# A change to a kernel

A Trainium2 kernel in raw Bass. Each change is traced through the code before it is run; then its result is given, and at the end why.

## The inputs

From the reference program:

~~~python
kernel_name = 'mk_prb_d1_jaxref_r4_d2ff12'
_drawn_inputs = setup_inputs
def setup_inputs(seed: int=0):
    np.random.seed(seed)
    _w = jnp.asarray
    def _L0_attn_setup():
        import jax, jax.numpy as jnp
        import numpy as np
        B, S, E, H = (2, 512, 256, 16)
        D = E // H
        NEG_INF = -1e+30
        def alibi_slopes(n_head):
            return jnp.asarray([2.0 ** (-8.0 * (i + 1) / n_head) for i in range(n_head)], dtype=jnp.float32)
        key = jax.random.key(seed)
        ks = jax.random.split(key, 5)
        scale = 0.02
        return {'x': jax.random.normal(ks[0], (B, S, E), dtype=jnp.float32), 'W_kqv': jax.random.normal(ks[1], (E, 3 * E), dtype=jnp.float32) * scale, 'b_kqv': jnp.zeros((3 * E,), dtype=jnp.float32), 'W_proj': jax.random.normal(ks[2], (E, E), dtype=jnp.float32) * scale, 'b_proj': jnp.zeros((E,), dtype=jnp.float32), 'slopes': alibi_slopes(H)}
    _L0_attn_in = _L0_attn_setup()
    def _L0_ffn_setup():
        import jax, jax.numpy as jnp
        import numpy as np
        key = jax.random.key(seed)
        k0, k1, k2, k3 = jax.random.split(key, 4)
        B, S, D, F, E = (8, 512, 256, 512, 8)
        x = jax.random.normal(k0, (B, S, D), dtype=jnp.float32)
        Wg = jax.random.normal(k1, (D, E), dtype=jnp.float32) * 0.02
        W1 = jax.random.normal(k2, (E, D, F), dtype=jnp.float32) * 0.02
        W2 = jax.random.normal(k3, (E, F, D), dtype=jnp.float32) * 0.02
        return {'x': x, 'Wg': Wg, 'W1': W1, 'W2': W2}
    _L0_ffn_in = _L0_ffn_setup()
    _d = {'L0_attn_x': _L0_attn_in['x'], 'L0_attn_W_kqv': _L0_attn_in['W_kqv'], 'L0_attn_b_kqv': _L0_attn_in['b_kqv'], 'L0_attn_W_proj': _L0_attn_in['W_proj'], 'L0_attn_b_proj': _L0_attn_in['b_proj'], 'L0_attn_slopes': _L0_attn_in['slopes'], 'L0_ffn_Wg': _L0_ffn_in['Wg'], 'L0_ffn_W1': _L0_ffn_in['W1'], 'L0_ffn_W2': _L0_ffn_in['W2']}
    _x0 = _d['L0_attn_x']
    _d['L0_attn_x'] = jax.random.normal(jax.random.fold_in(jax.random.key(seed), 1), (8, 512, 256), dtype=_x0.dtype)
    del _x0
    return _d
def setup_inputs(seed=0):
    import zlib
    import numpy as np
    out = dict(_drawn_inputs(seed))
    spreads = {'L0_attn_b_kqv': (0.0, 0.278), 'L0_attn_b_proj': (0.0, 0.1)}
    factors = {'L0_ffn_Wg': 4.0, 'L0_ffn_W1': 3.803, 'L0_ffn_W2': 3.721, 'L0_attn_slopes': 2.909}
    for name, (base, spread) in spreads.items():
        noise = np.random.default_rng([zlib.crc32(name.encode()), seed]).standard_normal(out[name].shape)
        drawn = base * np.exp(spread * noise) if base else spread * noise
        out[name] = jnp.asarray(drawn.astype(out[name].dtype))
    for name, factor in factors.items():
        out[name] = (out[name] * factor).astype(out[name].dtype)
    return out
~~~

## The kernel

This version passes the check below. Parts that the changes do not touch are left out, as marked.

~~~python
from contextlib import ExitStack
import concourse.bass as bass
from concourse import mybir
F32, F16, BF16 = mybir.dt.float32, mybir.dt.float16, mybir.dt.bfloat16
I32, U32 = mybir.dt.int32, mybir.dt.uint32
U8 = mybir.dt.uint8
ALU = mybir.AluOpType
ACT = mybir.ActivationFunctionType
AX = mybir.AxisListType.X
P = 128
B, S, E, H, D = 8, 512, 256, 16, 16
T = B * S
NT = T // P
TB = S // P
EC = E // P
X, FF = 8, 512
# ... lines 17 to 28 left out
HG = 4
NG = H // HG
# ... lines 31 to 39 left out
HALF = 64
R_DATA = 3
BLOCKS = 3
ROWS = BLOCKS * D
# ... lines 44 to 46 left out
FARS = HALF - R_FREE
FAR = -(-S // (FARS + 1))
MID = 256
VW = D + 1
ROW = 2 * E + 4
BITS = 30
ROUTED = 4
SCATTERS = [(5, 2), (5, 3), (6, 0), (6, 1), (6, 2), (6, 3), (7, 0), (7, 1)]
# ... lines 55 to 61 stand in the diff
NU = len(UNITS)
PARTS = [(e, (i,), ts) for i in range(2) for ts in ((0,), (1, 3)) for e in range(2)] + [(e, (0, 1), (2,)) for e in range(2)]
NSJ = len(PARTS)
SLOTS_ROW = NSJ * NG
LEAD = 10
EARLY_C = {1: 0, 3: 1}
EARLY = len(EARLY_C) + TB
# ... lines 69 to 75 stand in the diff
TOTAL_AT = {at_slot(n, u + 5): it for it, (n, u) in enumerate(STEPS)}
TAKE_AT = {at_slot(n, u + 6): it for it, (n, u) in enumerate(STEPS)}
assert 2 * len(STEPS) == BITS
UNITS_BY = lambda n, u: min((n * SLOTS_ROW + u + LEAD) // 2, NU * NG * (B - 1))
UNITS_AT = lambda n, u: range(UNITS_BY(n, u) if n + u else 0, UNITS_BY(n, u + 1))
TURN = SLOTS_ROW - LEAD + 1
PROJECT = {(2, 7): 0, (2, 9): 1, (3, 4): 2, (3, 7): 3}
RESIDUAL = {(2, 8): 0, (3, 0): 1, (3, 5): 2, (3, 8): 3}
PROJECT_LAST = {(2, 9): 0, (3, 1): 1, (3, 4): 2, (3, 6): 3}
# ... lines 85 to 92 stand in the diff
    qk_d = [nc.dram_tensor(f"{n}_parts", [B, 2, r, NP * S], F16, kind="Internal").ap() for n, r in (("k", ROWS), ("q", QROWS))]
    xa_d = nc.dram_tensor("x_plus_attention", [T, E], F32, kind="Internal").ap()
    ws_d = nc.dram_tensor("expert_parts", [X, P, 2, 2, 1024], F16, kind="Internal").ap()
    xs_d = nc.dram_tensor("sorted_rows", [TILES * P, ROW], F16, kind="Internal").ap()
    xs_words = xs_d.bitcast(I32)
    out_rows = out.rearrange("b s e -> (b s) e")
    xa_t = xa_d.rearrange("(b t p) e -> b p t e", p=P, t=TB)
    with ExitStack() as ctx:
        sb_at = {}
        def sb(name, shape, dt):
            sb_at[name] = -(-nc.sbuf_base // 32) * 32
            return ctx.enter_context(nc.sbuf_tensor(name, shape, dt))
        def sem(name):
            return ctx.enter_context(nc.semaphore(name))
        def sems(name, n=2):
            return [sem(f"{name}{i}") for i in range(n)]
        ps = ctx.enter_context(nc.psum_tensor("ps", [P, 8, 512], F32))
        bank = [ps[:, i, :] for i in range(8)]
        id16 = sb("id16", [P, P], F16)
        idf = sb("idf", [P, P], F32)
# ... lines 113 to 118 left out
        id64 = sb("id64", [P, HALF], BF16)
# ... lines 120 to 124 left out
        x_last = tables[:, 0:TB * E].rearrange("p (t e) -> p t e", t=TB)
        iot = sb("iot", [P, TILES * X], I32)
        w_h = sb("w_h", [P, EC, 3 * E + X], F16)
        w_l = sb("w_l", [P, EC, 3 * E + X], F16)
# ... lines 129 to 134 left out
        qs = sb("qs", [P, 2, NP, S], F16)
        w2_low = sb("w2_low", [P, X, 1024], F16)
        ks = sb("ks", [P, 2, NP, S], F16)
        pr_all = sb("pr_all", [P, 8, W_ALL], F32)
# ... lines 139 to 149 stand in the diff
        w_low = sb("w_low", [P, 2, 512], F16)
        lg = sb("lg", [P, NT, X], F32)
# ... lines 152 to 161 left out
        found = sb("found", [P, 1], I32)
# ... lines 163 to 169 left out
        pos = sb("pos", [P, NT], I32)
        ecmp = sb("ecmp", [P, TILES, X], F32)
# ... lines 172 to 183 stand in the diff
            n = n_bytes // 4
            v = flat[:, at[0]:at[0] + n]
# ... lines 186 to 189 left out
        xin = [cut(4096, F32, "p (t e) -> p t e", t=TB) for _ in range(3)]
        xn = cut(4096, F32, "p (t e) -> p t e", t=TB)
        xt = [cut(4096, F16, "p (a k n) -> p a k n", a=2, k=EC) for _ in range(2)]
        pt = [[cut(2048, F16, "p (s n) -> p s n", s=2) for _ in range(4)] for _ in range(2)]
# ... lines 194 to 196 left out
        token = sb("token", [P, 8, 2], I32)
        bst = sb("bst", [P, TB, 6], F32)
        mv = sb("mv", [P, TB, 2], F32)
        std = sb("std", [P, TB], F32)
        rstd = sb("rstd", [P, TB], F32)
# ... lines 202 to 214 left out
        const_made = sem("const_made")
        pool_step = sem("pool_step")
        w_in, b_in, sl_in, cst_in = sem("w_in"), sem("b_in"), sem("sl_in"), sem("cst_in")
        x0_high, wl_made = sem("x0_high"), sem("wl_made")
        dve_step = sem("dve_step")
        act_step = sem("act_step")
        w_split = sem("w_split")
        x_in, x_free = sems("x_in", 3), sem("x_free")
        stats = sem("stats")
        std_made = sem("std_made")
        xn_made, xw_made = sem("xn_made"), sem("xw_made")
        t_made, t_used = sem("t_made"), sem("t_used")
        qk_made, hi_made, lo_made = sem("qk_made"), sem("hi_made"), sem("lo_made")
        parts_out = [sems(f"parts_out{p}_", 4) for p in range(2)]
        v_made, v_used = sem("v_made"), sem("v_used")
        we_in, we_hi, we_lo, we_out = sems("we_in"), sem("we_hi"), sem("we_lo"), sems("we_out")
        sl_made, al_made, rows_in = sem("sl_made"), sem("al_made"), sems("rows_in", 3)
        lg_made, exp8, pr_made = sem("lg_made"), sem("exp8"), sem("pr_made")
        grp_in = [sems(f"grp_in{p}_", NG) for p in range(2)]
        xr_in, xa_out = sem("xr_in"), sem("xa_out")
# ... lines 235 to 241 stand in the diff
        masks_made = sem("masks_made")
        pos_made, scattered, list_init, w1_in, w2_in = sem("pos_made"), sems("scattered", X), sem("list_init"), sem("w1_in"), sem("w2_in")
        xs_in, xT_in, h_made, hg_made, hh_made, hl_made, o_made, ob_made = (
            sems("xs_in", SLOTS), sems("xT_in", SLOTS), sem("h_made"), sem("hg_made"), sem("hh_made"),
# ... lines 246 to 257 stand in the diff
        def after(eng, signal, value):
            if not isinstance(value, int) or value > 0:
                eng.wait_ge(signal, value)
        def wait_apart(eng, signal, value):
            eng.wait_ge(signal, value)
            eng.sem_inc(apart, 1)
        def score_bank(v):
# ... lines 265 to 270 stand in the diff
        def halves(st, rows):
            return [st[HALF * e + rows.start:HALF * e + rows.stop] for e in range(2)]
# ... lines 273 to 275 left out
        def shift_half(eng, n, e):
            for r in range(2):
                row = HALF * e + R_SHIFT + r
                eng.dma_start(qs[row:row + 1, n % 2].rearrange("p c (t q) -> p (c t) q", q=P),
                              cc[NP * TB * e:NP * TB * (e + 1), r, :]).then_inc(c_in[n % 2], 16)
        @block.sync
        def _(sp):
            sp.dma_start(xin[0], x_t[0]).then_inc(x_in[0], 16)
            sp.dma_start(wk_f[:, :, 0:3 * E], w_kqv.rearrange("(k p) c -> p k c", p=P)).then_inc(w_in, 16)
            sp.dma_start(wk_f[:, :, 3 * E:], wg.rearrange("(k p) c -> p k c", p=P)).then_inc(w_in, 16)
            for c in range(4):
                sp.dma_start(bqk[:, c:c + 1], b_kqv[c * P:(c + 1) * P].rearrange("(h d) -> d h", d=D),
                             allow_slow_non_contiguous=True).then_inc(b_in, 16)
            sp.dma_start(sl[0:3, 0, :], slopes.partition_broadcast(3)).then_inc(sl_in, 16)
            sp.dma_start(wp[:, :, :], w_proj.rearrange("(i p) n -> p i n", p=P)).then_inc(cst_in, 16)
# ... lines 291 to 293 left out
            def alibi_rows():
                sp.wait_ge(al_made, NP)
                for p in range(2):
                    sp.dma_start(qs[HALF:HALF + 3, p], qs[0:3, 1]).then_inc(rows_in[1], 16)
# ... lines 298 to 314 left out
            for n in range(B):
                if n == 1:
                    sp.wait_ge(const_made, 9)
                    sp.dma_start(qk_d[1][:, :, ROWS:QROWS, :].rearrange("b a r m -> (b a) (r m)"),
                                 empty[0:2 * B, 0:S][:, None, :].broadcast_to([2 * B, 2 * NP, S])).then_inc(zrows_in, 16)
# ... lines 320 to 337 left out
            def load_quarter(q):
                x_, a_, j = q // 2 % X, q // (2 * X), q % 2
                after(sp, we_lo, q - 1)
# ... lines 341 to 350 left out
                    sp.dma_start(ws_d[x_, :, part, a_, j * 512:(j + 1) * 512], wq_part[j][part]).then_inc(we_out[j], 16)
            def shift_rows(n):
# ... lines 353 to 366 stand in the diff
            sp.wait_ge(v_made, NT)
# ... lines 368 to 374 left out
            for n in range(B):
                for g in range(NG):
# ... lines 377 to 382 left out
                        shift_rows(n + 1)
# ... lines 384 to 398 stand in the diff
                        load_x(n)
# ... lines 400 to 407 stand in the diff
                        for j in range(2):
# ... lines 409 to 414 left out
            sp.wait_ge(y_made, NG * B - 1)
# ... lines 416 to 444 left out
        def _(pool):
            step = [0]
            def mark(ins):
                step[0] += 1
                ins.then_inc(pool_step, 1)
                pool.wait_ge(pool_step, step[0])
# ... lines 451 to 489 left out
            for p in range(2):
                pool.memset(vt[:, 4 * p:4 * p + 4].rearrange("p b t h w -> p (b t h) w")[:, :, D:VW], 1.0).then_inc(const_made, 1)
# ... lines 492 to 495 left out
            def empty_list(part):
                n_ = TILES // FILLS
                pool.dma_start(xs_words.rearrange("(s p) c -> p s c", p=P)[:, part * n_:(part + 1) * n_, :],
                               empty[:, :].bitcast(I32)[:, None, :].broadcast_to([P, n_, ROW // 2])).then_inc(list_init, 16)
# ... lines 500 to 526 left out
            def constant_rows(e):
                def constants(dst, src):
                    n = dst.shape[0]
                    pool.dma_start(dst, c_rows[src][:, None, :].broadcast_to([n, dst.shape[1], S])).then_inc(rows_in[0], 16)
                r0 = HALF * e
# ... lines 532 to 539 left out
            def slope_rows(e):
                for c in range(0, NP, 2):
                    pool.tensor_copy(qs[0:3, e, c:c + 2], sl[0:3, 6, :].rearrange("p (c e) -> p e c", e=2)[:, e, c:c + 2, None]
                                     .broadcast_to([3, 2, S])).then_inc(al_made, 1)
# ... lines 544 to 559 left out
            mark(pool.iota(xnp[:, :, 2 * E:2 * E + 2].bitcast(I32).rearrange("p t a -> p (t a)"), pattern=[[P, NT]], base=0,
# ... lines 561 to 571 left out
            def expert_low(q):
                j = q % 2
                pool.wait_ge(we_hi, q + 1)
# ... lines 575 to 587 stand in the diff
                else:
                    pool.wait_ge(x_last_in, 16)
                rows = xr[:, :, :] if n < B - 1 else x_last
                for t in range(TB):
                    last = pool.tensor_tensor(rows[:, t, :], rows[:, t, :], xb[:, :], ALU.add)
                last.then_inc(xr_made, 1)
            def scatter(t):
                pool.indirect_dma_start(out=xs_words, out_offset=bass.IndirectOffsetOnAxis(ap=pos[:, t:t + 1].bitcast(U32), axis=0),
                                        in_=xnp[:, t, :].bitcast(I32), in_offset=None).then_inc(scattered[t // PER_EXPERT], 16)
# ... lines 597 to 601 left out
            for n in range(B):
                for g in range(NG):
                    G = NG * n + g
                    hg = HG * (g % 2)
# ... lines 606 to 608 left out
                    for i in range(2):
                        pool.wait_ge(exp_made, NSJ * G + 4 * (i + 1))
                        h0 = hg + 2 * i
                        if n < MASKED:
                            for h in (h0, h0 + 1):
                                causal(pr_all[:, h, 0:2 * S].rearrange("p (t q) -> p t q", q=S)[:, :, 0:P], 2)
                            causal(pr_all[:, h0:h0 + 2, W_AT[3]:W_AT[3] + P], 2)
                        if i == 0 and n < X - 1:
                            expert_low(NQ * (n + 1) + g)
# ... lines 618 to 627 stand in the diff
                        pool.wait_ge(xb_made, 1)
                        add_bias(0)
                    elif n > 1 and g == 0:
# ... lines 631 to 647 left out
            pool.wait_ge(y_made, NG * B)
# ... lines 649 to 664 left out
        def _(act):
# ... lines 666 to 668 left out
            def take_rows(n):
                act.wait_ge(t_made, n + 1)
                after(act, v_made, 4 * (n - 1))
                act.activation(xt[n % 2][:, 0].rearrange("p k n -> p (k n)"), bank[0].bitcast(F16), ACT.Copy).then_inc(t_used, 1)
# ... lines 673 to 679 left out
            act.activation(xnp[:, 0:TB, 0:E], xn, ACT.Copy).then_inc(x0_high, 1)
            act.wait_ge(w_in, 32)
            for k in range(EC):
                act.activation(w_h[:, k, 0:2 * E].rearrange("p (c d h) -> p c d h", d=D, h=8),
                               wk_f[:, k, 0:2 * E].rearrange("p (c h d) -> p c d h", d=D, h=8),
                               ACT.Copy, scale=WQ).then_inc(w_split, 1)
            act.activation(w_h[:, :, 2 * E:], wk_f[:, :, 2 * E:], ACT.Copy, scale=WS).then_inc(w_split, 1)
# ... lines 687 to 689 left out
            act.activation(bqk[:, :], bqk[:, :], ACT.Copy, scale=WQ).then_inc(act_step, 1)
# ... lines 691 to 693 left out
            for n in range(B):
                def hi(c):
                    act.wait_ge(qk_made, 4 * n + c + 1)
                    after(act, parts_out[n % 2][c], 32 * (n // 2))
                    act.activation(pt[n % 2][c][:, 0, :], bank[2 + c], ACT.Identity, bias=bqk[:, c:c + 1]).then_inc(hi_made, 1)
# ... lines 699 to 707 left out
                for t in range(TB):
                    act.wait_ge(v_made, 4 * n + t + 1)
                    vb = bank[6 + t % 2]
                    act.activation(vt[:, n, t, :, 0:D], vb[:, 0:E].rearrange("p (h d) -> p h d", h=H), ACT.Copy, scale=1.0 / WS)
                    act.activation(lg[:, 4 * n + t, :], vb[:, E:E + X], ACT.Copy, scale=1.0 / WS).then_inc(v_used, 1)
            act.wait_ge(lg_made, 1)
            act.activation(pe8[:, :, :], lg[:, :, :], ACT.Exp).then_inc(exp8, 1)
            def expert_high(q):
                j = q % 2
                act.wait_ge(we_in[j], 16 * (q // 2 + 1))
                after(act, we_out[j], 32 * min(q // 2, X) + 16 * max(q // 2 - X, 0))
                act.activation(high_part(q), wq[j], ACT.Copy, scale=WS)
# ... lines 720 to 727 stand in the diff
                    shift_half(act, 0, 1)
                expert_high(q)
            for n in range(B):
                for g in range(NG):
                    G = NG * n + g
                    after(act, y_made, G - 1)
                    for k, (e, cs, ts) in enumerate(PARTS):
                        v = NSJ * G + k
                        src, c0, h0 = score_bank(v), W_AT[ts[0]], HG * (g % 2) + e + 2 * cs[0]
                        if len(cs) == 2:
                            src, dst = src.rearrange("p (c n) -> p c n", c=2), pr_all[:, h0:h0 + 3:2, c0:c0 + S // 2]
                        else:
# ... lines 740 to 756 stand in the diff
            def cross(s):
                q = s % HID
                act.wait_ge(h_made, s + 1)
                after(act, hl_made, s - HID + 1)
                act.activation(hg[:, q, :].rearrange("p (f n) -> p f n", f=FC), hidden(s)[:, :, 1, :],
                               ACT.Copy).then_inc(cross_out, 1)
            def gelu(s):
                q = s % HID
                act.wait_ge(h_summed, s + 1)
                act.activation(hg[:, q, :], hg[:, q, :], ACT.Gelu, scale=1.0 / WS).then_inc(hg_made, 1)
            def high(s):
                q = s % HID
                act.wait_ge(hg_made, s + 1)
                after(act, o_made, s - HID + 1)
                act.activation(hh[:, q, 0, :], hg[:, q, :], ACT.Copy).then_inc(hh_made, 1)
# ... lines 772 to 782 left out
        def _(dve):
            step = [0]
            def mark(ins):
                step[0] += 1
                ins.then_inc(dve_step, 1)
                dve.wait_ge(dve_step, step[0])
# ... lines 789 to 810 left out
            dve.tensor_tensor(xnp[:, 0:TB, E:2 * E], xn, xnp[:, 0:TB, 0:E], ALU.subtract).then_inc(xw_made, 1)
# ... lines 812 to 819 left out
            def take_low(n):
                dve.wait_ge(t_made, n + 1)
                after(dve, v_made, 4 * (n - 1))
                dve.tensor_copy(xt[n % 2][:, 1].rearrange("p k n -> p (k n)"), bank[1].bitcast(F16)).then_inc(t_used, 1)
            take_low(0)
            dve.wait_ge(w_split, 3)
            dve.scalar_tensor_tensor(out=w_l[:, :, 2 * E:], in0=wk_f[:, :, 2 * E:], scalar=WS, in1=w_h[:, :, 2 * E:],
                                     op0=ALU.mult, op1=ALU.subtract).then_inc(wl_made, 1)
# ... lines 828 to 875 left out
            bc = lambda ap: ap[:, :, None].broadcast_to([P, NT, X])
# ... lines 877 to 879 left out
            dve.memset(bank[6], 0.0).then_inc(y_zero, 1)
            dve.wait_ge(bias_made, 1)
            dve.tensor_tensor(xb[:, :], bank[7][:, 0:E], xb[:, :], ALU.add).then_inc(xb_made, 1)
            def make_shift(n1):
# ... lines 884 to 886 left out
                v = bank[7][0:HALF, 256:256 + P]
# ... lines 888 to 907 stand in the diff
                dve.tensor_tensor(xr[:, t, :], src, xr[:, t, :], ALU.add).then_inc(xadd_made, 1)
# ... lines 909 to 913 left out
            mark(dve.reciprocal(r32[:, 2, :], r32[:, 1, :]))
            mark(dve.tensor_tensor(pr[:, :, :].rearrange("p e t -> p t e"), pe8[:, :, :], bc(r32[:, 2, :]), ALU.mult))
            dve.sem_inc(pr_made, 1)
            def turn_back():
                dve.wait_ge(prt_made, 1)
                mark(dve.tensor_copy(prt, bank[7][:, 0:256]))
            def bisect_count(it):
                mark(dve.tensor_tensor(cand[:, :].bitcast(U32), thr[:, :].bitcast(U32).broadcast_to([P, 3]), bits[:, it, :],
# ... lines 922 to 998 left out
            def list_experts():
                dve.wait_ge(list_init, 16 * FILLS)
                TT(ecmp[:, :, :], r8[:, 4, :][:, None, :].broadcast_to([P, TILES, X]), sno[:, :, :], ALU.is_le)
                mark(dve.tensor_reduce(eidf[:, :], ecmp[:, :, :], AX, ALU.add))
            def pack_experts():
                mark(dve.tensor_scalar(eidf[:, :], eidf[:, :], float(X - 1), None, ALU.min))
                groups = lambda ap: ap.rearrange("p (a s) -> p a s", s=SLOTS)
                TT(groups(eidf[:, :]), groups(eidf[:, :]), place[:, None, :].broadcast_to([P, TILES // SLOTS, SLOTS]),
                   ALU.mult)
# ... lines 1008 to 1017 left out
            for n in range(B):
                for g in range(NG):
                    for k in range(NSJ):
                        u = NSJ * g + k
                        for m in UNITS_AT(n, u):
# ... lines 1023 to 1030 stand in the diff
                        if (n, g, k) == (0, 0, 1):
                            turn_back()
# ... lines 1033 to 1047 left out
            def combine(s, k, q):
                dve.wait_ge(o_made, s + 1)
                dve.wait_ge(xg_in[q], k * 16 + 16)
                after(dve, ob_out[q], k * 16)
# ... lines 1052 to 1059 stand in the diff
                v = x_last[:, 2 * j:2 * j + 2, :]
                dve.tensor_tensor(v, bank[7 - 2 * j].rearrange("p (t e) -> p t e", t=2), v, ALU.add).then_inc(xadd_made, 2)
# ... lines 1062 to 1071 left out
        def _(pe):
            pe.wait_ge(const_made, 3)
            def six(out, lhs, rhs):
                terms = [(0, 0), (0, 1), (1, 0)]
                for k in range(EC):
                    for j, (a_, b_) in enumerate(terms):
                        last = pe.matmul(out, lhs(a_, k), rhs(b_, k), start=(k == 0 and j == 0),
                                         stop=(k == EC - 1 and j == 2))
# ... lines 1080 to 1091 left out
            pe.wait_ge(wl_made, 4 * EC)
# ... lines 1093 to 1126 left out
            for n in range(B):
# ... lines 1128 to 1137 left out
                if n == 0:
                    pe.wait_ge(wl_made, 4 * EC + 1)
# ... lines 1140 to 1151 left out
            pe.wait_ge(y_zero, 1)
            def scores(n, g, k):
# ... lines 1154 to 1160 left out
                elif v >= V_LAST + len(LAST_BANKS):
                    pe.wait_ge(exp_made, v - len(LAST_BANKS) + 1)
                dst, c0 = score_bank(v), 0
                masked = n >= MASKED
                if masked:
                    apart_ = {0: 1, 1: 6, 2: 4}[ts[0]]
                    blocks = dst.rearrange("p (a n) -> p a n", n=HALF)
                    n_b = len(ts) * len(cs)
                    for h in range(2):
                        diag = blocks[:, h:h + apart_ * (n_b - 1) + 1:apart_, :]
                        pe.matmul(diag, late64[rows, h, :], id64[rows, None, :].broadcast_to([HALF, n_b, HALF]),
                                  start=(h == 0), stop=False, skip_group_check=True)
                for i in cs:
                    for t in ts:
                        w = S - t * P
                        last = pe.matmul(dst[:, c0:c0 + w], ks[rows, p, 2 * g + i, t * P:(t + 1) * P], qs[rows, p, 2 * g + i, t * P:S],
                                         start=not masked, stop=True, skip_group_check=True)
                        c0 += w
                last.then_inc(s_made, 1)
            def with_v(G, blocks):
                n, g = G // NG, G % NG
                for t in blocks:
                    if t == 0:
                        if n < MASKED:
# ... lines 1185 to 1205 stand in the diff
                    last.then_inc(pj_made, 1)
            def total(it):
                pe.wait_ge(cnt_made, it + 1)
                pe.matmul(bank[7][:, 384:387], own[:, :], cnt1[:, :], start=True, stop=True).then_inc(tot_made, 1)
            def over_limit():
                pe.wait_ge(cnt_made, BITS // 2 + 1)
                pe.matmul(bank[7][:, 384:384 + X], ones[:, :], cnt[:, :], start=True, stop=True).then_inc(tot_made, 1)
            def turn_chances():
                pe.wait_ge(pr_made, 1)
                v = pr[:, :, :].rearrange("p e t -> p (e t)").rearrange("p (m b) -> p m b", b=2)
                for b in range(2):
                    last = pe.transpose(bank[7][:, b * P:(b + 1) * P], v[:, :, b], idf[:, :])
                last.then_inc(prt_made, 1)
            def turn_limits():
                pe.wait_ge(thr_made, 1)
                pe.transpose(bank[7][:, 0:P], thr[:, 0:1].broadcast_to([P, P]), idf[:, :]).then_inc(prt_made, 1)
# ... lines 1222 to 1234 left out
            for n in range(B):
                for g in range(NG):
                    G = NG * n + g
                    for k in range(NSJ):
# ... lines 1239 to 1241 left out
                        if n > 0 and u == 0:
                            pe.wait_ge(c_made, n + 1)
                            after(pe, xadd_made, TB * (n - 1))
# ... lines 1245 to 1248 left out
                        if n < B - 1 and u == TURN:
                            after(pe, xadd_made, TB * n - 2)
# ... lines 1251 to 1259 left out
                            over_limit()
                        if (n, g, k) == (ROUTED, 0, 8):
# ... lines 1262 to 1270 stand in the diff
                            after(pe, xadd_made, TB * (n - 1) + t)
                            if g == 3 and n < B - 1:
# ... lines 1273 to 1275 left out
                            elif t == 0 and n < ROUTED:
                                pe.wait_ge(tot_read, len([a for a in STEPS if a < (n, 2 * NSJ)]))
                            project(n - 1, t, (0, 1), bank[7][:, 0:E])
# ... lines 1279 to 1286 left out
            def weights(bytes_, first, n):
                return bytes_[:, bass.ds(first, 2 * n)].bitcast(F16)
            def find_up(s):
                for f in range(FC):
                    for k in range(EC):
# ... lines 1292 to 1297 left out
            def up(s, e):
                q8 = s % SLOTS
                pe.wait_ge(xT_in[q8], s // SLOTS * 16 + 16)
                after(pe, h_summed, s - PAIRS + 1)
                for f in range(FC):
                    both, own_ = hidden(s)[:, f, :, :], hidden(s)[:, f, 0, :]
                    for k in range(EC):
                        hi, lo = (weights(w1_b, e * W1_STEP + w1_at(f, k, a_), P) for a_ in range(2))
                        pe.matmul(both, hi, xT[:, q8, k::EC, :], start=(k == 0), stop=(k == EC - 1), skip_group_check=True)
                        last = pe.matmul(own_, lo, xT[:, q8, k, :], start=False, stop=(k == EC - 1), skip_group_check=True)
                last.then_inc(h_made, 1)
            def down(s, e):
                q, out = s % HID, bank[OUT_BANKS[s % len(OUT_BANKS)]]
                pe.wait_ge(hl_made, s + 1)
                after(pe, ob_made, s - len(OUT_BANKS) + 1)
# ... lines 1313 to 1315 left out
                                         weights(w2_b[b_], e * W2_STEP + w2_at(f), E),
                                         start=(f == 0 and j == 0), stop=(f == FC - 1 and j == 2))
# ... lines 1318 to 1344 stand in the diff
            find_down(0)
            pe.wait_ge(we_hi, NQ * X)
# ... lines 1347 to 1372 left out
~~~

## The check

Each version is built for the chip and then run in the instruction-level simulator with its race detector on. The run must end, and the outputs must be finite and agree with the reference within bounds. A version can fail by a data race, a semaphore race, a deadlock, NaN or inf, wrong values, a read of memory that it has not written, or a refusal by the build. The simulator fills memory that was never written with NaN and refuses most reads of bytes that still belong to an earlier tile. The race detector takes semaphore waits and drains, with what follows from them, as order. Queue order serves between TensorE's matmuls and transposes, except in the row-tile case below; on another engine it does not order a compute instruction's write after an earlier compute instruction's read, whatever the distance. It also counts as data races, when nothing orders them, two engines on one PSUM bank and 32-partition quadrant, reads included; two matmuls from different row tiles of one tiling mode into one bank and quadrant; and two Pool instructions in which different Q7 cores both read or both write the same 16 partitions, the cores being counted from each operand's start partition. A wait on an engine's compute instruction covers its earlier compute instructions. Most reads of SBUF or PSUM bytes last written under another tensor's name are refused, padding included.

## Change 1, to the kernel above

~~~diff
--- before.py
+++ after.py
@@ -55,7 +55,6 @@
 PER_EXPERT = NT // X
 FILLS = 10
 FILLS_FIRST = 5
-TURNED = 5 * NG + 2
 HALVES = 3
 NO_TOKEN = 1 << 20
 UNITS = [((0, 3),), ((1, 3),), ((0, 2), (0, 0)), ((1, 2), (1, 0)), ((0, 1), (1, 1))]
@@ -69,7 +68,7 @@
 MASKED = 6
 SELECTS = 7
 V_LAST = SLOTS_ROW * (B - 1)
-LAST_BANKS = (4, 5, 0, 1, 2, 3)
+LAST_BANKS = (4, 5, 0, 1)
 STEPS = [(0, u) for u in (1, 8, 15, 22, 29, 36)] + [(n, u) for n in range(1, ROUTED) for u in (2, 8, 14)]
 at_slot = lambda n, u: (n + u // SLOTS_ROW, u % SLOTS_ROW // NSJ, u % NSJ)
 COUNT_AT = {at_slot(n, u): it for it, (n, u) in enumerate(STEPS)}
@@ -85,8 +84,21 @@
 RESIDUAL_LAST = {(3, 0): 0, (3, 3): 1, (3, 5): 2, (3, 8): 3}
 W_AT = (0, 512, 1024, 896)
 W_ALL = 1280
-PIECES_AT = {3: (0,), 6: (1, 2, 3)}
-PIECES_LAST = {5: (0,), 7: (1, 2, 3)}
+GROUPS = NG * B
+AWAY = GROUPS - 5
+def values_at():
+    pieces, copies, turns, scales, pairs, packs = ({} for _ in range(6))
+    for y in range(GROUPS - 1):
+        own_, next_ = NSJ * (y + 1), NSJ * (y + 2)
+        first, second, copy, turn, scale, pair, pack = {
+            GROUPS - 3: (4, 6, 8, 10, 10, 12, 13),
+            GROUPS - 2: (3, 5, 7, 9, 9, 0, 0)}.get(y, (6, 8, 10, 12, 13, 14, 15))
+        pieces[own_ + first], pieces[own_ + second] = (y, (0,)), (y, (1, 2, 3))
+        copies[own_ + copy], turns[own_ + turn], scales[own_ + scale] = y, y, y
+        if y % 2:
+            pairs[own_ + pair], packs[own_ + pack] = y // 2, y // 2
+    return pieces, copies, turns, scales, pairs, packs
+PIECES_AT, COPY_AT, TURN_AT, SCALE_AT, PAIR_AT, PACK_AT = values_at()
 NQ = 4
 def layer(nc, x, w_kqv, b_kqv, w_proj, b_proj, slopes, wg, w1, w2, out):
     x_t = x.rearrange("b (t p) e -> b p t e", p=P)
@@ -139,11 +151,10 @@
         vt = sb("vt", [P, B, TB, H, VW], F32)
         xnp = sb("xnp", [P, NT, ROW], F16)
         ysb = sb("ysb", [P, 2, S], F32)
-        yt = sb("yt", [P, S // 32, 32], F32)
         rec = sb("rec", [P, S // 32], F32)
-        rec_wide = sb("rec_wide", [P, S], F32)
-        yn_all = sb("yn", [P, 2 + HALVES, S], F32)
-        yn, yp = yn_all[:, 0:2], yn_all[:, 2:]
+        yqp = sb("yqp", [P, 1 + HALVES, S], F32)
+        yq = yqp[:, 0].rearrange("p (t a h d) -> p t a h d", t=TB, a=2, d=D)
+        yp = yqp[:, 1:]
         xr = sb("xr", [P, TB, E], F32)
         mx = sb("mx", [P, 2, 2, NP, TB], F32)
         cc = sb("cc", [HALF, 2, P], F16)
@@ -172,12 +183,11 @@
         eidf = sb("eidf", [P, TILES], F32)
         place = sb("place", [P, SLOTS], F32)
         codes = sb("codes", [P, TILES // SLOTS], I32)
-        posi = rec_wide[:, :].bitcast(I32)
-        wp_wide = rec_wide[:, :].rearrange("p (g n) -> p g n", g=2)
+        posi = ysb[:, 1, :].bitcast(I32)
         c_rows = ysb[:, 0, :].bitcast(F16)[:, 0:S]
         K_POS, K_ONES = slice(0, 3), slice(32, 34)
         K_FAR, Q_FAR = slice(64, 64 + FARS), slice(96, 96 + FARS)
-        wk_f = yn_all[:, :, :].rearrange("p a b -> p (a b)")[:, 0:EC * (3 * E + X)].rearrange("p (k c) -> p k c", k=EC)
+        wk_f = yqp[:, :, :].rearrange("p a b -> p (a b)")[:, 0:EC * (3 * E + X)].rearrange("p (k c) -> p k c", k=EC)
         flat = pr_all[:, :, :].rearrange("p a b -> p (a b)")
         at = [0]
         def cut(n_bytes, dt, pattern=None, **dims):
@@ -235,7 +245,8 @@
         sm_made, max_made = sem("sm_made"), sem("max_made")
         ct_made, c_made, c_in = sem("ct_made"), sem("c_made"), sems("c_in")
         s_made, exp_made, sel_made = sem("s_made"), sem("exp_made"), sem("sel_made")
-        y_zero, y_made, y_copied, y_normal = sem("y_zero"), sem("y_made"), sem("y_copied"), sem("y_normal")
+        y_zero, y_made, y_copied = sem("y_zero"), sem("y_made"), sem("y_copied")
+        y_turned, y_scaled, pair_made, yp_made, yp_last = sem("y_turned"), sem("y_scaled"), sem("pair_made"), sem("yp_made"), sem("yp_last")
         pj_made, xadd_made = sem("pj_made"), sem("xadd_made")
         cnt_made, tot_made = sem("cnt_made"), sem("tot_made")
         rt_dve, rt_pe = sem("rt_dve"), sem("rt_pe")
@@ -246,12 +257,11 @@
             sem("hl_made"), sem("o_made"), sem("ob_made"))
         cross_out, h_summed = sem("cross_out"), sem("h_summed")
         xg_in, ob_out = sems("xg_in", SLOTS), sems("ob_out", SLOTS)
-        rec_made = sem("rec_made")
         consts = sem("consts")
         apart = sem("apart")
         zrows_in, bias_made, xb_made = sem("zrows_in"), sem("bias_made"), sem("xb_made")
-        yp_in, xr_made = sems("yp_in", NG), sem("xr_made")
-        x_last_in, wide_zero, wide_in = sem("x_last_in"), sem("wide_zero"), sem("wide_in")
+        xr_made = sem("xr_made")
+        x_last_in = sem("x_last_in")
         marks_read, tot_read = sem("marks_read"), sem("tot_read")
         prt_made, thr_made = sem("prt_made"), sem("thr_made")
         block = ctx.enter_context(nc.Block(no_gpsimd_drain=True))
@@ -265,6 +275,12 @@
             if v < V_LAST:
                 return bank[4 + v % 2]
             return bank[LAST_BANKS[(v - V_LAST) % len(LAST_BANKS)]]
+        def y_bank(y):
+            return bank[6] if y < AWAY or y == GROUPS - 1 else bank[2]
+        def pair_bank(m, late=False):
+            if m == GROUPS // 2 - 1:
+                return bank[6] if late else bank[4]
+            return bank[6] if 2 * m + 1 < AWAY else bank[3]
         def hidden(s):
             b = HID_BANKS[s % PAIRS]
             return ps[:, b:b + 2, :].rearrange("p b (f j n) -> p (b f) j n", f=FC // 2, j=2)
@@ -353,14 +369,6 @@
                 sp.wait_ge(c_made, n + 1)
                 for e in range(2 if n else 1):
                     shift_half(sp, n, e)
-            def pack(G):
-                half, r0 = G // 2, HALF * (G % 2)
-                sp.wait_ge(y_normal, G + 1)
-                if half >= HALVES:
-                    sp.wait_ge(pj_made, TB * ((half - HALVES) // 2 + 1))
-                for j in range(HG):
-                    sp.dma_start(yp[r0 + D * j:r0 + D * (j + 1), half % HALVES, :], yn[32 * j:32 * j + D, G % 2, :]
-                                 ).then_inc(yp_in[G % NG], 16)
             def store_sum(n):
                 sp.wait_ge(xadd_made, TB * (n + 1))
                 sp.dma_start(xa_t[n], xr[:, :, :]).then_inc(xa_out, 16)
@@ -384,15 +392,6 @@
                     if (n, g) == (B - 2, 1):
                         sp.wait_ge(pos_made, 2)
                         sp.dma_start(x_last, x_t[B - 1]).then_inc(x_last_in, 16)
-                    if (n, g) == (B - 1, 0):
-                        sp.wait_ge(wide_zero, 1)
-                        for j in range(HG):
-                            sp.dma_start(wp_wide[32 * j:32 * j + D], w_proj.rearrange("(g j d) n -> j d g n", g=NG, j=HG)[j, :, 2:4, :]
-                                         ).then_inc(wide_in, 16)
-                    if (n, g) in ((B - 1, 2), (B - 1, 3)):
-                        pack(NG * n + g - 2)
-                    elif g == 3:
-                        pack(NG * n)
                     if g == 3 and 0 < n < B - 1:
                         store_sum(n - 1)
                         sp.wait_ge(xa_out, 16 * n)
@@ -400,8 +399,6 @@
                     if n < B - 2:
                         sp.wait_ge(s_made, NSJ * (NG * n + g + 1))
                         load_group(n + 2, g)
-                    if NG * n + g >= 2 and g != 2 and (n, g) != (B - 1, NG - 1):
-                        pack(NG * n + g - 2)
                     if (n, g) >= (ROUTED + 2, 0):
                         x_ = NG * (n - ROUTED - 2) + g
                         sp.wait_ge(scattered[x_], 16 * PER_EXPERT)
@@ -575,13 +572,6 @@
                 for half in (slice(0, 256), slice(256, 512)):
                     last = pool.tensor_tensor(wq_part[j][1][:, half], wq[j][:, half], high_part(q)[:, half], ALU.subtract)
                 last.then_inc(we_lo, 1)
-            def normalise(G):
-                pool.wait_ge(rec_made, G + 1)
-                if G >= 2:
-                    pool.wait_ge(yp_in[(G - 2) % NG], 16 * HG * ((G - 2) // NG + 1))
-                for half in (slice(0, S // 2), slice(S // 2, S)):
-                    last = pool.tensor_tensor(yn[:, G % 2, half], ysb[:, G % 2, half], rec_wide[:, half], ALU.mult)
-                last.then_inc(y_normal, 1)
             def add_bias(n):
                 if n < B - 1:
                     pool.wait_ge(xr_in, 16 * (n + 1))
@@ -618,10 +608,6 @@
                     if n < MASKED:
                         pool.wait_ge(exp_made, NSJ * (G + 1))
                         causal(pr_all[:, hg:hg + HG, W_AT[2]:W_AT[2] + P], HG)
-                    if 2 <= G < TURNED + 2:
-                        normalise(G - 2)
-                    if G == TURNED + 2:
-                        pool.memset(wp_wide, 0.0).then_inc(wide_zero, 1)
                     if (n, g) == (B - 1, 2):
                         add_bias(B - 1)
                     if n == 0 and g == 1:
@@ -720,8 +706,13 @@
                 act.activation(wq[j], wq[j], ACT.Copy, scale=WS).then_inc(we_hi, 1)
             def copy_y(G):
                 act.wait_ge(y_made, G + 1)
-                after(act, y_normal, G - 1)
+                after(act, y_turned, G - 1)
                 act.activation(ysb[:, G % 2, :], bank[6], ACT.Copy).then_inc(y_copied, 1)
+            def copy_pair(m, cols):
+                act.wait_ge(pair_made, m + 1)
+                if m >= HALVES:
+                    act.wait_ge(pj_made, TB * ((m - HALVES) // 2 + 1))
+                act.activation(yp[:, m % HALVES, cols], pair_bank(m)[:, cols], ACT.Copy).then_inc(yp_made, 1)
             for q in range(NQ):
                 if q == 2:
                     act.wait_ge(c_made, 1)
@@ -740,17 +731,20 @@
                             dst = pr_all[:, h0, c0:c0 + S]
                         act.wait_ge(s_made, v + 1)
                         act.activation(dst, src, ACT.Exp, scale=SCORE).then_inc(exp_made, 1)
-                        if k == (8 if n < B - 1 else 9) and G >= 1:
-                            copy_y(G - 1)
+                        if v in COPY_AT:
+                            copy_y(COPY_AT[v])
+                        if v in PACK_AT:
+                            copy_pair(PACK_AT[v], slice(0, S))
                         if (n, g, k) in ((B - 1, 0, 0), (B - 1, 3, 2)):
                             xs_ = slice(0, X - 1) if g == 0 else slice(X - 1, X)
                             for j in range(2):
                                 act.wait_ge(we_out[j], 32 * X + 16 * xs_.stop)
                             act.dma_start(w2_low[:, xs_], ws_d[xs_, :, 1, 1, :].rearrange("x p w -> p x w")).then_inc(w2_in, 16)
-                        if k == 5 and n < X - 1:
+                        if k == 7 and n < X - 1:
                             expert_high(NQ * (n + 1) + g)
             copy_y(NG * B - 1)
             act.activation(std[:, 0:1], epst[:, 0:1], ACT.Gelu).then_inc(act_step, 1)
+            copy_pair(GROUPS // 2 - 1, slice(0, S // 2))
             for j in range(2):
                 act.wait_ge(xadd_made, TB * (B - 1) + 2 * j + 2)
                 act.dma_start(xa_t[B - 1][:, 2 * j:2 * j + 2], x_last[:, 2 * j:2 * j + 2]).then_inc(xa_out, 16)
@@ -888,20 +882,15 @@
                 mark(dve.tensor_scalar(cc[:, 0, :], v, -1.0 / SHIFT, None, ALU.mult))
                 dve.scalar_tensor_tensor(out=cc[:, 1, :], in0=v, scalar=-1.0 / SHIFT, in1=cc[:, 0, :],
                                          op0=ALU.mult, op1=ALU.subtract).then_inc(c_made, 1)
-            def invert(G):
-                dve.wait_ge(y_copied, G + 1)
-                if G >= TURNED:
-                    dve.wait_ge(y_normal, G)
-                mark(dve.transpose(yt[:, :, :].rearrange("p b c -> p (b c)"), ysb[:, G % 2, :]))
-                mark(dve.reciprocal(rec[:, :], yt[:, :, D]))
-                if G >= TURNED:
-                    mark(dve.tensor_tensor(yt[:, :, 0:D], yt[:, :, 0:D], rec[:, :, None].broadcast_to([P, S // 32, D]), ALU.mult))
-                    dve.wait_ge(yp_in[(G - 2) % NG], 16 * HG * ((G - 2) // NG + 1))
-                    dve.transpose(yn[:, G % 2, :], yt[:, :, :].rearrange("p b c -> p (b c)")).then_inc(y_normal, 1)
-                    return
-                after(dve, y_normal, G)
-                dve.transpose(rec_wide[:, :], rec[:, :, None].broadcast_to([P, S // 32, 32])
-                              ).then_inc(rec_made, 1)
+            def scale(y):
+                dve.wait_ge(y_turned, y + 1)
+                v = y_bank(y).rearrange("p (a b) -> p a b", b=32)
+                mark(dve.reciprocal(rec[:, :], v[:, :, D]))
+                if y % 2 == 0:
+                    after(dve, pair_made, y // 2)
+                heads = v.rearrange("p (t h) b -> p t h b", t=TB)[:, :, :, 0:D]
+                dve.tensor_tensor(yq[:, :, y % 2], heads, rec[:, :].rearrange("p (t h) -> p t h", t=TB)[:, :, :, None]
+                                  .broadcast_to([P, TB, HG, D]), ALU.mult).then_inc(y_scaled, 1)
             def residual(n, t, src):
                 dve.wait_ge(xr_made, n + 1)
                 dve.wait_ge(pj_made, TB * n + t + 1)
@@ -1023,8 +1012,8 @@
                             row_max(1 + m // (NU * NG), m // NU % NG, m % NU)
                         if n < B - 1 and u == TURN + 1:
                             make_shift(n + 1)
-                        if k == 2 and NG * n + g >= 2:
-                            invert(NG * n + g - 2)
+                        if SLOTS_ROW * n + u in SCALE_AT:
+                            scale(SCALE_AT[SLOTS_ROW * n + u])
                         sums = RESIDUAL if n < B - 1 else RESIDUAL_LAST
                         if n > 0 and (g, k) in sums:
                             residual(n - 1, sums[g, k], bank[7][:, 0:E])
@@ -1052,8 +1041,9 @@
                 dve.scalar_tensor_tensor(out=ob[:, q, :], in0=bank[OUT_BANKS[q % len(OUT_BANKS)]][:, 0:E],
                                          scalar=token[:, q, 1:2].bitcast(F32), in1=xg[:, q, :],
                                          op0=ALU.mult, op1=ALU.add).then_inc(ob_made, 1)
-            invert(NG * B - 2)
-            invert(NG * B - 1)
+            scale(GROUPS - 1)
+            dve.wait_ge(pair_made, GROUPS // 2)
+            dve.tensor_copy(yp[:, (GROUPS // 2 - 1) % HALVES, S // 2:], pair_bank(GROUPS // 2 - 1, True)[:, S // 2:]).then_inc(yp_last, 1)
             dve.wait_ge(xr_made, B)
             for j in range(2):
                 dve.wait_ge(pj_made, TB * (B - 1) + 2 * j + 2)
@@ -1185,21 +1175,39 @@
                             pe.wait_ge(sel_made, SELECTS * (G + 1))
                         else:
                             pe.wait_ge(exp_made, NSJ * (G + 1))
-                        after(pe, y_copied, G)
+                        if G > AWAY:
+                            pe.wait_ge(y_copied, G)
+                        elif G % 2 == 0:
+                            after(pe, yp_made, G // 2)
+                        else:
+                            pe.wait_ge(y_scaled, G)
                     for h in range(HG):
                         last = pe.matmul(bank[6][32 * h:32 * h + VW, t * P:S], vt[:, n, t, g * HG + h, :],
                                          pr_all[:, HG * (g % 2) + h, W_AT[t]:W_AT[t] + S - t * P], start=(t == 0),
                                          stop=(t == TB - 1), skip_group_check=True)
                 if t == TB - 1:
                     last.then_inc(y_made, 1)
+            def turn_y(y):
+                pe.wait_ge(y_copied, y + 1)
+                after(pe, y_scaled, y)
+                for t in range(TB):
+                    last = pe.transpose(y_bank(y)[:, t * P:(t + 1) * P], ysb[:, y % 2, t * P:(t + 1) * P], idf[:, :])
+                last.then_inc(y_turned, 1)
+            def turn_pair(m):
+                pe.wait_ge(y_scaled, 2 * m + 2)
+                after(pe, yp_made, m)
+                for t in range(TB):
+                    last = pe.transpose(pair_bank(m, t >= TB // 2)[:, t * P:(t + 1) * P], yqp[:, 0, t * P:(t + 1) * P], idf[:, :])
+                last.then_inc(pair_made, 1)
             def turn_max(n1):
                 pe.wait_ge(max_made, NU * NG * (n1 + 1))
                 pe.transpose(bank[7][0:HALF, 256:256 + P], mx[:, n1 % 2].rearrange("p e c t -> p (e c t)"),
                              idf[:, :]).then_inc(ct_made, 1)
             def project(n, t, halves_, dst, begin=True):
                 for i in halves_:
-                    for g in (2 * i, 2 * i + 1):
-                        pe.wait_ge(yp_in[g], 16 * HG * (n + 1))
+                    pe.wait_ge(yp_made, 2 * n + i + 1)
+                    if 2 * n + i == GROUPS // 2 - 1 and t >= TB // 2:
+                        pe.wait_ge(yp_last, 1)
                     last = pe.matmul(dst, yp[:, (2 * n + i) % HALVES, t * P:(t + 1) * P], wp[:, i, :], start=(begin and i == 0),
                                      stop=(i == 1), skip_group_check=True)
                 if halves_[-1] == 1:
@@ -1262,9 +1270,13 @@
                             count_marks(1)
                         if (n, g, k) == (ROUTED + 1, 0, 1):
                             count_marks(2)
-                        pieces = PIECES_AT if n < B - 1 else PIECES_LAST
-                        if k in pieces and G >= 1:
-                            with_v(G - 1, pieces[k])
+                        v = NSJ * G + k
+                        if v in PIECES_AT:
+                            with_v(*PIECES_AT[v])
+                        if v in TURN_AT:
+                            turn_y(TURN_AT[v])
+                        if v in PAIR_AT:
+                            turn_pair(PAIR_AT[v])
                         places = PROJECT if n < B - 1 else PROJECT_LAST
                         if (g, k) in places and n > 0:
                             t = places[g, k]
@@ -1318,27 +1330,21 @@
                 last.then_inc(o_made, 1)
             def last_dst(t):
                 return bank[7 - 2 * (t // 2)][:, t % 2 * E:(t % 2 + 1) * E]
-            def last_strip(G):
-                pe.wait_ge(y_normal, G + 1)
-                for t in range(TB):
-                    last = pe.matmul(last_dst(t), yn[:, G % 2, t * P:(t + 1) * P], wp_wide[:, G % 2, :],
-                                     start=(G < NG * B - 1 and t % 2 == 0), stop=(G == NG * B - 1), skip_group_check=True)
-                    if G == NG * B - 1:
-                        last.then_inc(pj_made, 1)
             pe.wait_ge(exp_made, NSJ * NG * B)
             pe.wait_ge(xadd_made, TB * (B - 1))
             e = [expert(code[s // SLOTS], s % SLOTS) for s in range(WORK)]
             find_up(0)
             with_v(NG * B - 1, range(TB))
-            pe.wait_ge(wide_in, 16 * HG)
-            last_strip(NG * B - 2)
             for t in range(TB):
-                project(B - 1, t, (0,), last_dst(t), begin=False)
+                project(B - 1, t, (0,), last_dst(t), begin=t % 2 == 0)
+            turn_y(GROUPS - 1)
             pe.wait_ge(w1_in, 16 * X)
-            last_strip(NG * B - 1)
             up(0, e[0])
             find_up(1)
+            turn_pair(GROUPS // 2 - 1)
             up(1, e[1])
+            for t in range(TB):
+                project(B - 1, t, (1,), last_dst(t))
             find_up(2)
             pe.wait_ge(y_copied, NG * B)
             up(2, e[2])
~~~

### Trace

1. The hunks, in order.
 - `TURNED` goes.
 - `LAST_BANKS` shrinks to (4, 5, 0, 1).
 - `PIECES_AT`, `COPY_AT`, `TURN_AT`, `SCALE_AT`, `PAIR_AT` and `PACK_AT` come from `values_at`.
 - `yt`, `rec_wide` and `yn` go. `yqp` [P, 4, 512] holds `yq`, `yp` and the alias `wk_f`. `posi` moves to `ysb[:, 1]`.
 - Semaphores: `y_turned`, `y_scaled`, `pair_made`, `yp_made`, `yp_last` replace eight others.
 - `y_bank` and `pair_bank` choose banks 6, 2, 3, 4.
 - SP loses `pack` and the `wp_wide` loads; Pool loses `normalise` and the wide memset.
 - ACT gains `copy_pair`, and `expert_high` moves from k 5 to 7. DVE gets `scale`.
 - PE gets `turn_y`, `turn_pair`, new `with_v` waits and a new tail.

2. Slot tables. NSJ is 8+2 = 10, GROUPS 32, AWAY 27, V_LAST 280.
 - y=0: pieces 16 and 18, copy 20, turn 22, scale 23.
 - y=1: pieces 26 and 28, copy 30, turn 32, scale 33, pair 34, pack 35. The first piece of y=2 is at 36.
 - y=27: pieces 286 and 288, copy 290, turn 292, scale 293, pair 294, pack 295.
 - y=28: 296, 298, 300, 302, 303.
 - y=29: 304, 306, 308, 310, 310, pair 312, pack 313.
 - y=30: 313, 315, 317, 319, 319.
 Could a key be overwritten? No two values in one table agree, and the zeros for y=30 stay unused because y is even.

3. Layout. `turn_y` puts query q on the partition and 32h+d in the column, at 128t. `v` splits this with a = 4t+h, and column D holds the sum. `yq[:, :, y % 2]` stores at 128t+64a+16h+d. `turn_pair` returns row 64a+16h+d, which is the row the removed `pack` filled (`r0 + D * j`), so `wp[:, i, :]` still matches. The DVE product has three free dims, one PSUM input and one SBUF input, which is legal.

4. Unused rows of bank 6. `with_v` writes 17 rows per quadrant. Are rows 17 to 31 readable and finite? `dve.memset(bank[6], 0.0)` fills them first. Later they hold turned values from `turn_y` or `turn_pair`, which are finite. They come out as columns 17 to 31, which `heads` and `v[:, :, D]` skip.

5. Bank 6 ownership, G ≤ 26. `turn_y` waits `y_copied` y+1, so ACT has read. `scale` waits `y_turned`. `turn_pair` waits `y_scaled` 2m+2. For odd G the next `with_v` waits `y_scaled` G, the scale of G-1. For even G it waits `yp_made` G/2, the pair copy. At G=2 that is `yp_made` 1, given by ACT after slot 35, before PE slot 36. Each reader is closed.

6. The boundary. G=27 waits `y_scaled` 27, which is `scale(26)` at 283, before its piece at 286. G=28 waits `y_copied` 28; values 27 to 30 turn in bank 2, so bank 6 is free after the copy. Bank 2 is reused at 302 after `after(pe, y_scaled, y)`, and bank 3 at 312 after `yp_made` 14.
 Do row-max reads still use banks 2 and 3 at 292? `UNITS_BY` caps at the 140 units in row 6. Any DVE read there precedes `scale(26)`, and `turn_y(27)` waits `y_scaled` 27.

7. `LAST_BANKS` of 4. `v >= V_LAST + len(LAST_BANKS)` waits exp_made v-3, exactly the exp of v-4. For 280 and 281 the deciding waits are left out; for 280 to 283 the banks are the same as in the version before.

8. Is `rec` rewritten while the previous product reads it? DVE queue order does not help. `scale(y)` waits `y_turned` y+1, and PE's `turn_y(y)` waited `y_scaled` y. That closes it. `mark` orders reciprocal before product. For `yq`, the even scale waits `pair_made` y//2, and the following odd scale comes after it on DVE.

9. `ysb` and `yp`. `copy_y(G)` waits `y_turned` G-1, so `turn_y(G-2)` is done. `copy_pair(m)`: m=3 waits pj 4 (row 0); m=5 waits 8 (row 1); m=14 waits 24 (row 5); m=15 waits 28 (row 6, last project at slot 316). Slot m%3 is free each time. `project` waits 2n+i+1, so row 0 needs 2, given at slot 55, and is projected at 67 onward.

10. Aliases. `wk_f` needs 2·776 = 1552 floats of 2048. Its readers finish before `w_split`/`wl_made` steps that precede `scale(0)`, and ACT reaches `yp[0]` only through `pair_made`, hence DVE. `posi` is setup data; its lines are left out. `copy_y(1)` writes `ysb[:, 1]` after `y_made`, which follows `sel_made` from Pool, covering earlier Pool work.

11. Deadlock in the loops. ACT's copy at v needs PE's piece at v-2. PE's turn needs the copy at v-2. DVE's scale needs the turn at v-1, or at v for 310 and 319, where PE's same-slot duties need only earlier DVE slots: the project at 311 needs the residual at 310, which follows `scale(29)`. For `expert_high` at k=7, Pool's `expert_low` in group G waits it before the masks of i=1. PE needs `sel_made` of G at slot 10(G+1)+6, so ACT reaches k=7 of group G first.

12. The tail. PE does `with_v(31)`, project half 0 on `yp_made` 15, `turn_y(31)` in bank 6 (waits `y_copied` 32 and `y_scaled` 31), `up(0)`, `turn_pair(15)`, `up(1)`, then half 1. Bits: t=0 starts bank 7 and t=1 overwrites on clear bits; bank 5 likewise with t=2 and 3. Half 1 has i=1, so start is False and adds. `pj_made` rises four times.
 Pair 15: columns 0 to 255 sit in bank 4 for ACT, 256 to 511 in bank 6 for DVE, so the two readers use different banks. `project` waits `yp_made` 16 and, for t ≥ 2, `yp_last`.

13. Could `up(0)` or `up(1)` hit bank 2, 3, 4 or 6? `turn_y(31)` has waited the scale of 30 (bank 2), and `yp_made` 15 frees bank 3. `HID_BANKS` is left out; a pair holding bank 4 or 6 under `up(1)` would collide with the pair copy. Both stood before the `y_copied` wait in the old tail, beside live banks 5 and 7, which leaves banks 0 to 3 as the natural two pairs. `up(2)` follows the projection, so banks 4 and 6 are read by then.

14. Could `up(0)` wait on something behind the projection? It needs `xT_in` and `w1_in`. `xT_in` serves sorted rows, whose scatters do not read `x_last`; its issuing lines are left out. `h_summed` is not waited on for s < PAIRS.

15. The removed `y_normal`, `yp_in` and `wide_zero` waits on SP and Pool guarded only removed buffers; the `pj_made` wait of `pack`, for `yp`, is now in `copy_pair`. `store_sum` keeps `xadd_made`, and `load_group` keeps `s_made`. SBUF use and semaphore count fall.

16. Weighing. No printed line yields a fault. The riskiest new access is the pair turn back into bank 6 before the next value product, closed by `after(pe, yp_made, G // 2)`; the tail's banks 4 and 6 come next, closed by `yp_made` 16 and `yp_last`. The remaining doubt is the unseen hidden banks and `posi` lines. The forecast is a pass.

Verdict before the run: it passes the check (chance of passing: 79 in 100).

### Result

The version passed the check. It also gave the right result on a Trainium2 chip.

## Why change 1 passed

A near version failed with a data race:

~~~text
PsumBankConflict: PSUM bank conflict (core 0): Activation READ(ps) and the earlier DVE READ(ps) both use PSUM bank 4, partitions 0-31, and nothing orders them: the earlier instruction is DVE instruction #650 and engine Activation is only synchronized with DVE instructions through #649.
Prior Instruction I-4626 : DVE TensorCopy wait:S[pair_made]>=16 out=[dt.float32@yqp_set+768:[[2048, 128], [1, 256]]] in=[dt.float32@ps_set+2304:[[4096, 128], [1, 256]]]  update:S[yp_last]++1
[cut]
~~~

From that version to this one:

~~~diff
--- before.py
+++ after.py
@@ -278,6 +278,8 @@
         def y_bank(y):
             return bank[6] if y < AWAY or y == GROUPS - 1 else bank[2]
-        def pair_bank(m):
-            return bank[4] if m == GROUPS // 2 - 1 else bank[6] if 2 * m + 1 < AWAY else bank[3]
+        def pair_bank(m, late=False):
+            if m == GROUPS // 2 - 1:
+                return bank[6] if late else bank[4]
+            return bank[6] if 2 * m + 1 < AWAY else bank[3]
         def hidden(s):
             b = HID_BANKS[s % PAIRS]
@@ -1042,5 +1044,5 @@
             scale(GROUPS - 1)
             dve.wait_ge(pair_made, GROUPS // 2)
-            dve.tensor_copy(yp[:, (GROUPS // 2 - 1) % HALVES, S // 2:], pair_bank(GROUPS // 2 - 1)[:, S // 2:]).then_inc(yp_last, 1)
+            dve.tensor_copy(yp[:, (GROUPS // 2 - 1) % HALVES, S // 2:], pair_bank(GROUPS // 2 - 1, True)[:, S // 2:]).then_inc(yp_last, 1)
             dve.wait_ge(xr_made, B)
             for j in range(2):
@@ -1196,5 +1198,5 @@
                 after(pe, yp_made, m)
                 for t in range(TB):
-                    last = pe.transpose(pair_bank(m)[:, t * P:(t + 1) * P], yqp[:, 0, t * P:(t + 1) * P], idf[:, :])
+                    last = pe.transpose(pair_bank(m, t >= TB // 2)[:, t * P:(t + 1) * P], yqp[:, 0, t * P:(t + 1) * P], idf[:, :])
                 last.then_inc(pair_made, 1)
             def turn_max(n1):
~~~

The place most easily broken is the last pair's evacuation, where two engines read turned results with no order between them. ACT runs `copy_pair(GROUPS // 2 - 1, slice(0, S // 2))`; DVE runs `dve.tensor_copy(yp[:, (GROUPS // 2 - 1) % HALVES, S // 2:], ...)`. Both are released by `pair_made` 16; ACT's other wait, `pj_made` 28, is for earlier PE projections and does not order it with the DVE copy.

In the near version `pair_bank(m)` gave `bank[4]` for both halves. Its message names the DVE TensorCopy with `wait:S[pair_made]>=16` and `in=...ps_set+2304`, which is 4·512 + 256: bank 4, second half. The ACT read of the same bank and partitions is unordered with it. Disjoint columns do not help. The deciding rule, in the message and on the Trainium skill's PSUM page, is that two engines may not use one bank and quadrant at once, reads included.

Here `return bank[6] if late else bank[4]` sends blocks t = 2 and 3 to bank 6, and the DVE copy passes `True`, so the reads use different banks. Bank 6 is free for this: `turn_pair` waits `y_scaled` 32, so `scale(31)` has read it. Bank 4 is free after `exp_made` 320. `project` then waits `yp_made` 16 and, for t ≥ 2, `yp_last`.

The trace in hindsight. The forecast was right. Step 12 decided it: "the two readers use different banks". The near version's race is exactly what that step excludes. The recount agrees: 10 parts per group; turns at 302 and 310; pair turns at 294 and 312; `copy_pair` waits of 4, 8, 24 and 28; 1552 of 2048 floats.

Step 13 rested on a guess about `HID_BANKS`, step 10 on unseen `posi` lines, step 14 on unseen `xT_in` lines, and step 7 on unseen waits for 280 and 281. The result settles these for the simulator, and the chip gave the right values. Step 16 ranked the tail banks only second, although the near failure lies there.

To carry over. When one PSUM result is split between ACT and DVE to shorten a tail, check the bank of each half as well as its columns: with both readers released by the same semaphore and nothing ordering one after the other, the halves need different banks or quadrants, and each bank's earlier reader must be finished.
